# Opening of the attention pass cut to the first two blocks of batch 0, with the other two handed to the background prologue

A Trainium2 kernel in Tile, reviewed for correctness before it was run.

## The reference

~~~python
import numpy as np
import jax
import jax.numpy as jnp
def _softmax(x, axis=-1):
    return jax.nn.softmax(x, axis=axis)
def _gelu(x):
    return jax.nn.gelu(x, approximate=True)
def _silu(x):
    return jax.nn.silu(x)
def _sigmoid(x):
    return jax.nn.sigmoid(x)
def _layernorm(x, axis=-1, eps=1e-05):
    m = jnp.mean(x, axis=axis, keepdims=True)
    v = jnp.var(x, axis=axis, keepdims=True)
    return (x - m) / jnp.sqrt(v + eps)
def _scatter_add(tgt, idx, src, axis=0):
    return tgt.at[idx].add(src)
def _segment_sum(src, seg, n):
    return jax.ops.segment_sum(src, seg, n)
kernel_name = 'mk_adaln_d1_jaxref_r4_254cea'
def setup_inputs(seed: int=0):
    np.random.seed(seed)
    _w = jnp.asarray
    def _L0_attn_setup():
        import jax, jax.numpy as jnp
        import numpy as np
        D = 256
        H = 16
        HD = D // H
        B = 2
        T = 512
        def _apply_rotary(x, rope):
            x1, x2 = (x[..., ::2], x[..., 1::2])
            sin, cos = (rope[..., ::2], rope[..., 1::2])
            return jnp.concatenate([x1 * cos - x2 * sin, x1 * sin + x2 * cos], axis=-1)
        key = jax.random.key(seed)
        k0, k1, k2 = jax.random.split(key, 3)
        s = 1.0 / np.sqrt(D)
        return {'x': jax.random.normal(k0, (B, T, D), dtype=jnp.float32), 'qkv_w': jax.random.normal(k1, (D, 3 * D), dtype=jnp.float32) * s, 'qkv_b': jnp.zeros((3 * D,), dtype=jnp.float32), 'out_w': jax.random.normal(k2, (D, D), dtype=jnp.float32) * s, 'out_b': jnp.zeros((D,), dtype=jnp.float32)}
    _L0_attn_in = _L0_attn_setup()
    def _L0_ffn_setup():
        import jax, jax.numpy as jnp
        import numpy as np
        B, S, H = (1, 512, 256)
        E = 16
        I = 192
        TOPK = 4
        G = 4
        TOPK_G = 2
        SCALE = 2.5
        N_SHARED = 1
        def _route(x, gate_w, gate_bias):
            n = x.shape[0]
            logits = jnp.einsum('nh,eh->ne', x.astype(jnp.float32), gate_w)
            scores = jax.nn.sigmoid(logits)
            sb = scores + gate_bias
            gs = sb.reshape(n, G, E // G)
            group_scores = jnp.sum(jax.lax.top_k(gs, 2)[0], axis=-1)
            _, gidx = jax.lax.top_k(group_scores, TOPK_G)
            gmask = jnp.sum(jax.nn.one_hot(gidx, G, dtype=sb.dtype), axis=1)
            emask = jnp.repeat(gmask, E // G, axis=-1)
            masked = jnp.where(emask > 0, sb, -jnp.inf)
            _, tidx = jax.lax.top_k(masked, TOPK)
            w = jnp.take_along_axis(scores, tidx, axis=1)
            w = w / (jnp.sum(w, axis=-1, keepdims=True) + 1e-20)
            return (tidx, w * SCALE)
        key = jax.random.key(seed)
        ks = jax.random.split(key, 9)
        def rn(k, shape, scale=0.02):
            return jax.random.normal(k, shape, dtype=jnp.float32) * scale
        return dict(hidden_states=jax.random.normal(ks[0], (B, S, H), dtype=jnp.float32), gate_w=rn(ks[1], (E, H)), gate_bias=jax.random.normal(ks[2], (E,), dtype=jnp.float32) * 0.1, w1=rn(ks[3], (E, I, H)), w2=rn(ks[4], (E, H, I)), w3=rn(ks[5], (E, I, H)), ws1=rn(ks[6], (I * N_SHARED, H)), ws2=rn(ks[7], (H, I * N_SHARED)), ws3=rn(ks[8], (I * N_SHARED, H)))
    _L0_ffn_in = _L0_ffn_setup()
    _L0_c = _w((lambda *s: np.random.randn(*s).astype(np.float32) * 0.05)(4, 256))
    _L0_wmod = _w((lambda *s: np.random.randn(*s).astype(np.float32) * 0.05)(256, 6 * 256) * 256 ** (-0.5))
    _d = {'L0_attn_x': _L0_attn_in['x'], 'L0_attn_qkv_w': _L0_attn_in['qkv_w'], 'L0_attn_qkv_b': _L0_attn_in['qkv_b'], 'L0_attn_out_w': _L0_attn_in['out_w'], 'L0_attn_out_b': _L0_attn_in['out_b'], 'L0_ffn_gate_w': _L0_ffn_in['gate_w'], 'L0_ffn_gate_bias': _L0_ffn_in['gate_bias'], 'L0_ffn_w1': _L0_ffn_in['w1'], 'L0_ffn_w2': _L0_ffn_in['w2'], 'L0_ffn_w3': _L0_ffn_in['w3'], 'L0_ffn_ws1': _L0_ffn_in['ws1'], 'L0_ffn_ws2': _L0_ffn_in['ws2'], 'L0_ffn_ws3': _L0_ffn_in['ws3'], 'L0_c': _L0_c, 'L0_wmod': _L0_wmod}
    _x0 = _d['L0_attn_x']
    _d['L0_attn_x'] = jax.random.normal(jax.random.fold_in(jax.random.key(seed), 1), (4, 2048, 256), dtype=_x0.dtype)
    del _x0
    return _d
def reference(L0_attn_x, L0_attn_qkv_w, L0_attn_qkv_b, L0_attn_out_w, L0_attn_out_b, L0_ffn_gate_w, L0_ffn_gate_bias, L0_ffn_w1, L0_ffn_w2, L0_ffn_w3, L0_ffn_ws1, L0_ffn_ws2, L0_ffn_ws3, L0_c, L0_wmod):
    def _L0_attn_ref(x, qkv_w, qkv_b, out_w, out_b):
        import jax, jax.numpy as jnp
        import numpy as np
        D = 256
        H = 16
        HD = D // H
        B = 2
        T = 512
        def _apply_rotary(x, rope):
            x1, x2 = (x[..., ::2], x[..., 1::2])
            sin, cos = (rope[..., ::2], rope[..., 1::2])
            return jnp.concatenate([x1 * cos - x2 * sin, x1 * sin + x2 * cos], axis=-1)
        Bx, Tx, Dm = x.shape
        qkv = (x @ qkv_w + qkv_b).reshape(Bx, Tx, 3, H, HD).transpose(2, 0, 3, 1, 4)
        q, k, v = (qkv[0], qkv[1], qkv[2])
        inv_freq = 1.0 / 10000.0 ** (jnp.arange(0, HD, 2, dtype=jnp.float32) / HD)
        t = jnp.arange(Tx, dtype=jnp.float32)
        freqs = t[:, None] * inv_freq[None, :]
        rope = jnp.concatenate([jnp.sin(freqs), jnp.cos(freqs)], axis=-1)
        q = _apply_rotary(q, rope)
        k = _apply_rotary(k, rope)
        scale = HD ** (-0.5)
        scores = jnp.einsum('bhqd,bhkd->bhqk', q, k) * scale
        causal_mask = jnp.triu(jnp.ones((Tx, Tx), dtype=bool), 1)
        scores = jnp.where(causal_mask, -jnp.inf, scores)
        attn = jax.nn.softmax(scores, axis=-1)
        out = jnp.einsum('bhqk,bhkd->bhqd', attn, v)
        out = out.transpose(0, 2, 1, 3).reshape(Bx, Tx, Dm)
        return out @ out_w + out_b
    def _L0_ffn_ref(hidden_states, gate_w, gate_bias, w1, w2, w3, ws1, ws2, ws3):
        import jax, jax.numpy as jnp
        import numpy as np
        B, S, H = (1, 512, 256)
        E = 16
        I = 192
        TOPK = 4
        G = 4
        TOPK_G = 2
        SCALE = 2.5
        N_SHARED = 1
        def _route(x, gate_w, gate_bias):
            n = x.shape[0]
            logits = jnp.einsum('nh,eh->ne', x.astype(jnp.float32), gate_w)
            scores = jax.nn.sigmoid(logits)
            sb = scores + gate_bias
            gs = sb.reshape(n, G, E // G)
            group_scores = jnp.sum(jax.lax.top_k(gs, 2)[0], axis=-1)
            _, gidx = jax.lax.top_k(group_scores, TOPK_G)
            gmask = jnp.sum(jax.nn.one_hot(gidx, G, dtype=sb.dtype), axis=1)
            emask = jnp.repeat(gmask, E // G, axis=-1)
            masked = jnp.where(emask > 0, sb, -jnp.inf)
            _, tidx = jax.lax.top_k(masked, TOPK)
            w = jnp.take_along_axis(scores, tidx, axis=1)
            w = w / (jnp.sum(w, axis=-1, keepdims=True) + 1e-20)
            return (tidx, w * SCALE)
        b, s, h = hidden_states.shape
        x = hidden_states.reshape(-1, h)
        tidx, tw = _route(x, gate_w, gate_bias)
        n = x.shape[0]
        combine = jnp.zeros((n, E), x.dtype).at[jnp.arange(n)[:, None], tidx].add(tw)
        g = jnp.einsum('nh,eih->nei', x, w1)
        u = jnp.einsum('nh,eih->nei', x, w3)
        hact = jax.nn.silu(g) * u * combine[:, :, None]
        y = jnp.einsum('nei,ehi->nh', hact, w2)
        shared = jnp.einsum('ni,hi->nh', jax.nn.silu(x @ ws1.T) * (x @ ws3.T), ws2)
        return (y + shared).reshape(b, s, h)
    x = L0_attn_x
    mod = (_silu(L0_c) @ L0_wmod).reshape(L0_c.shape[0], 6, 1, -1)
    sa, ca, ga, sb, cb, gb = (mod[:, 0], mod[:, 1], mod[:, 2], mod[:, 3], mod[:, 4], mod[:, 5])
    ga = (2 * (ga >= 0) - 1) * jnp.maximum(jnp.abs(ga), 0.25)
    gb = (2 * (gb >= 0) - 1) * jnp.maximum(jnp.abs(gb), 0.25)
    h = _layernorm(x, axis=-1) * (1 + ca) + sa
    x = x + ga * _L0_attn_ref(h, L0_attn_qkv_w, L0_attn_qkv_b, L0_attn_out_w, L0_attn_out_b)
    h = _layernorm(x, axis=-1) * (1 + cb) + sb
    x = x + gb * _L0_ffn_ref(h, L0_ffn_gate_w, L0_ffn_gate_bias, L0_ffn_w1, L0_ffn_w2, L0_ffn_w3, L0_ffn_ws1, L0_ffn_ws2, L0_ffn_ws3)
    return x
_drawn_inputs = setup_inputs
def setup_inputs(seed=0):
    import zlib
    import numpy as np
    out = dict(_drawn_inputs(seed))
    spreads = {'L0_attn_qkv_b': (0.0, 0.306), 'L0_attn_out_b': (0.0, 0.34)}
    factors = {'L0_ffn_gate_w': 8.0,
     'L0_ffn_gate_bias': 8.0,
     'L0_ffn_w1': 8.0,
     'L0_ffn_w2': 8.0,
     'L0_ffn_w3': 8.0,
     'L0_ffn_ws1': 8.0,
     'L0_ffn_ws2': 8.0,
     'L0_ffn_ws3': 8.0}
    for name, (base, spread) in spreads.items():
        noise = np.random.default_rng([zlib.crc32(name.encode()), seed]).standard_normal(out[name].shape)
        drawn = base * np.exp(spread * noise) if base else spread * noise
        out[name] = jnp.asarray(drawn.astype(out[name].dtype))
    for name, factor in factors.items():
        out[name] = (out[name] * factor).astype(out[name].dtype)
    return out
~~~

## The kernel before

This version passed the check below.

Parts that the change does not touch are left out, as marked.

~~~python
from contextlib import ExitStack
import concourse.bass as bass
import concourse.tile as tile
from concourse import mybir
from concourse.masks import make_causal_mask, make_identity
from concourse._compat import with_exitstack
F32 = mybir.dt.float32
FR = mybir.dt.float32r
BF = mybir.dt.bfloat16
U32 = mybir.dt.uint32
I32 = mybir.dt.int32
AF = mybir.ActivationFunctionType
ALU = mybir.AluOpType
AX = mybir.AxisListType
P = 128
B, T, D = 4, 2048, 256
H, HD = 16, 16
NG = 4
BT = 512
HB = BT // 2
NQ = T // BT
NB = B * NQ
E, I = 16, 192
EW = 2 * 2 * I + 2 * D
N = B * T
TT = 256
TC = TT // P
PHASES = (range(NB - NQ), range(NB - NQ, NB))
ROW = D + 4 + 4 + 8
VG = 4 * (HD + 1) + 16
SCALE = HD**-0.5
EPS = 1e-5
NEG = -1e30
class Budget:
# ... lines 35 to 40 left out
    def has(self, need):
        bank, vector, pool = need
        return bank <= self.bank and (not vector or self.vector > 0) and (not pool or self.pool > 0)
    def take(self, need):
        bank, vector, pool = need
# ... lines 46 to 48 left out
class Background:
# ... lines 50 to 58 left out
    def ready(self):
        if self.queue:
            self.need = next(self.queue[0])
    def pull(self, n=1):
        while n > 0 and self.queue:
            self.budget.take(self.need)
            n -= 1
# ... lines 66 to 71 left out
    def fill(self, n=99):
        while n > 0 and self.queue and self.budget.has(self.need):
            self.pull(1)
            n -= 1
    def drain(self):
        while self.queue:
            self.pull(1)
class Phase:
    def __init__(self, blocks):
# ... lines 81 to 103 left out
):
    nc = tc.nc
    PSUM = bass.MemoryType.PSUM
    EN = mybir.EngineType
    const = ctx.enter_context(tc.tile_pool(name="const", bufs=1))
    dram = ctx.enter_context(tc.tile_pool(name="dram", bufs=1, space=bass.MemoryType.DRAM))
    ident = const.tile([P, P], F32, name="ident")
    make_identity(nc, ident)
    mhalf = const.tile([P, 4], F32, name="mhalf")
    nc.vector.memset(mhalf, -0.5)
    cT = const.tile([P, 2, B], F32, name="cT")
    nc.sync.dma_start(cT, c)
    gwT = const.tile([P, 2, E], F32, name="gwT")
    gbias = const.tile([P, E], F32, name="gbias")
    bef = const.tile([P, E, E], F32, name="bef")
    sml = const.tile([P, 2 + len(PHASES), E], F32, name="sml")
    befb = const.tile([P, E, E], BF, name="befb")
    iota, steps = (sml[:, k, :] for k in range(2))
    iota_p = const.tile([P, 1], F32, name="iota_p")
    nc.gpsimd.iota(iota_p, [[0, 1]], base=0, channel_multiplier=1, allow_small_or_imprecise_dtypes=True)
    earlier = const.tile([P, P], BF, name="earlier")
# ... lines 125 to 129 left out
    ones = const.tile([P, P], BF, name="ones")
# ... lines 131 to 133 left out
    for k, ph in enumerate(phases):
        ph.xs = dram.tile([E * ph.region, ROW], F32, name=f"xs{k}")
        ph.yd = dram.tile([4 * ph.tokens + 2 * ph.pairs * TT, D], F32, name=f"yd{k}")
        ph.first = sml[:, 2 + k, :]
        ph.run = const.tile([P, E], F32, name=f"run{k}")
        ph.name = str(k)
    aside = const.tile([P, 2, TC], F32, name="aside")
# ... lines 141 to 144 left out
    four = const.tile([P, 4], F32, name="four")
# ... lines 146 to 148 left out
    zeros = const.tile([P, ROW], F32, name="zeros")
    mod = const.tile([P, 4, B], F32, name="mod")
    rowd = dram.tile([B, 4 * D], F32, name="rowd")
    def later_constants():
# ... lines 153 to 157 left out
        for ph in phases:
            nc.vector.tensor_copy(ph.run, ph.first)
    x1d = [dram.tile([P, 4 * D], F32, name=f"x1d{n}") for n in range(NB)]
    hTd = [dram.tile([P, 2 * BT], F32, name=f"hTd{n}") for n in range(NB)]
    rowx = const.tile([P, NB, 4, 4], U32, name="rowx")
    between = const.tile([1, 1], F32, name="between")
    def run(gen):
        while True:
            try:
# ... lines 167 to 169 left out
    def normalise(xb, pools, xn, apart=1):
        mv = pools.tile([P, 4, 2], F32, tag="mv", name="mv")
        for t in range(4):
            yield 0, 0.6, 0
            st = pools.tile([P, 6], F32, tag="bst", name="bst")
            nc.vector.bn_stats(st, xb[:, t, :])
            nc.vector.bn_aggr(mv[:, t, :], st)
        yield 0, 0.2, 1.0
        rs = pools.tile([P, 4], F32, tag="rs", name="rs")
# ... lines 179 to 182 left out
        for t in range(4):
            if t % 2 == 0:
                yield 0, 0.9, 0
            nc.vector.tensor_scalar(
                xn[:, t, :], xb[:, t, :], mv[:, t, 0:1], rs[:, t : t + 1], ALU.subtract, ALU.mult
            )
        return xn
    def transposed(rows, to, pools, psum, tag, evict):
        hT = pools.tile([P, 2, BT], F32, tag=to, name=to, bufs=1)
        for k in range(2):
            if k:
                yield 1, 0, 0
            pt = psum.tile([P, BT], F32, tag=tag, name="pt")
# ... lines 196 to 201 left out
    def route(lg, tp, apart):
        sc = tp.tile([P, 4, E], F32, tag="sc", name="sc")
# ... lines 204 to 207 left out
        sb = tp.tile([P, 4, E], F32, tag="sb", name="sb")
# ... lines 209 to 211 left out
        prs = tp.tile([P, 16, 6], F32, tag="prs", name="prs", bufs=1)
# ... lines 213 to 215 left out
        gs = tp.tile([P, 4, 4], F32, tag="gs", name="gs")
        nc.vector.tensor_reduce(gs.rearrange("p t g -> p (t g)"), prs, AX.X, ALU.max)
        yield 0, 0.8, 0
        def ranks(v, k, allowed):
# ... lines 220 to 223 left out
            gt = tp.tile(full, BF, tag=f"gt{k}", name=f"gt{k}", bufs=1)
# ... lines 225 to 227 left out
            eq = tp.tile(full, BF, tag=f"eq{k}", name=f"eq{k}", bufs=1)
# ... lines 229 to 233 left out
            for out, in0, in1, op in todo:
                for t in (slice(0, 2), slice(2, 4)) if k == E else (slice(0, 4),):
                    if k == E:
                        yield 0, 0, 1.1
# ... lines 238 to 241 left out
            rk = tp.tile([P, 4, k], F32, tag=f"rk{k}", name=f"rk{k}")
# ... lines 243 to 245 left out
        am = tp.tile([P, 4, E], BF, tag="am", name="am")
# ... lines 247 to 256 left out
        ch = tp.tile([P, 4, E], F32, tag="ch", name="ch")
        nc.vector.scalar_tensor_tensor(ch, re, 4.0, am, ALU.is_lt, ALU.mult)
        w = tp.tile([P, 4, E], F32, tag="w", name="w")
        nc.vector.tensor_mul(w, ch, sc)
        den = tp.tile([P, 4], F32, tag="den", name="den")
# ... lines 262 to 269 left out
    def send(n, xp, tp, psum, tag, apart=1):
# ... lines 271 to 275 left out
        row = xp.tile([P, 4, ROW], F32, tag="xs", name="row")
        xb = row[:, :, :D]
        nc.sync.dma_start(xb, x1d[n].rearrange("p (t d) -> p t d", d=D))
        if modbs[1] != n // NQ:
            modbs[1] = n // NQ
            modb = tp.tile([P, 2, D], F32, tag="modb", name="modb", bufs=1)
# ... lines 282 to 285 left out
        for _ in range(2 + apart):
            yield 0, 0, 0
        h = yield from normalise(xb, tp, xb, apart)
        for m, op in ((1, ALU.mult), (0, ALU.add)):
            for t in (slice(0, 2), slice(2, 4)):
                yield 0, 0, 1.3
                nc.gpsimd.tensor_tensor(
# ... lines 293 to 302 left out
        lg = psum.tile([P, 4, E], F32, tag=tag, name="lg")
# ... lines 304 to 314 left out
        chb = tp.tile([P, 4, E], BF, tag="chb", name="chb")
# ... lines 316 to 318 left out
        pk = psum.tile([P, 5, E], F32, tag=tag, name="pk")
# ... lines 320 to 324 left out
        for t in range(1, 5):
            for at, width in (((t, 5 - t),) if t < 4 else ((4, 1),)):
                nc.tensor.matmul(
                    to[:, at * E : (at + width) * E],
                    lhsT=ones,
                    rhs=flat[:, : width * E],
# ... lines 331 to 334 left out
        pos = tp.tile([P, 4, E], F32, tag="pos", name="pos")
        nc.vector.tensor_add(pos, pk[:, :4, :], ph.run.unsqueeze(1).to_broadcast([P, 4, E]))
        nc.vector.tensor_add(ph.run, ph.run, pk[:, 4, :])
        yield 0, 0.9, 0
        full = [P, 4, 4, E]
        sel = tp.tile(full, F32, tag="sel", name="sel", bufs=1)
# ... lines 341 to 352 left out
        ):
            yield 0, 1.0, 0
            each = tp.tile(full, F32, tag="each", name="each", bufs=1)
            nc.vector.tensor_mul(each, sel, of)
            if to is None:
                got = tp.tile([P, 4, 4], F32, tag="got", name="got", bufs=1)
# ... lines 359 to 381 left out
    tabs = ctx.enter_context(tc.tile_pool(name="tabs", bufs=1))
    beyond = tabs.tile([P, 1], F32, name="beyond")
    beyondi = tabs.tile([P, 1], I32, name="beyondi")
    def find_tiles(ph):
        pairs = ph.pairs
        def small_tile(name, shape):
            return tabs.tile(shape, F32, tag=name, name=name)
        yield 0, 0.8, 0
        nrow = small_tile("nrow", [P, E])
        nc.vector.tensor_sub(nrow, ph.run, ph.first)
        more = small_tile("more", [P, E, E])
        ntile = small_tile("ntile", [P, E])
# ... lines 394 to 412 left out
        shift = small_tile("shift", [P, E])
        nc.vector.scalar_tensor_tensor(shift, upto, float(TT), ph.run, ALU.mult, ALU.subtract)
        last = small_tile("last", [P, 1])
        nc.vector.tensor_scalar_add(last, upto[:, E - 1 : E], -1.0)
# ... lines 417 to 419 left out
        for c_ in range(2):
            nc.vector.tensor_scalar(which[:, c_ : c_ + 1], iota_p, 2.0, float(c_), ALU.mult, ALU.add)
        at = small_tile("at", [P, 2])
        nc.vector.tensor_scalar(at, which, last, None, ALU.min)
        past = small_tile("past", both)
        nc.vector.tensor_tensor(
            past,
            upto.unsqueeze(1).to_broadcast(both),
            at.unsqueeze(2).to_broadcast(both),
            ALU.is_le,
        )
# ... lines 431 to 442 left out
        nc.vector.tensor_reduce(back, mine, AX.X, ALU.add)
        nc.vector.scalar_tensor_tensor(tab[:, :, 1], at, float(TT), back, ALU.mult, ALU.subtract)
        yield 0, 1.0, 0
        real = small_tile("real", [P, 2])
# ... lines 447 to 456 left out
        tabi = tabs.tile([P, 2, 3], I32, tag="tabi", name="tabi")
        nc.vector.tensor_copy(tabi, tab)
        tabd = dram.tile([pairs, 6], I32, name="tabd" + ph.name)
        nc.sync.dma_start(tabd, tabi[:pairs].rearrange("p c k -> p (c k)"))
        ph.table = tabs.tile([P, pairs, 2, 3], I32, name="table" + ph.name)
# ... lines 462 to 468 left out
        ph.whose = tabs.tile([P, pairs, 2], F32, name="whose" + ph.name)
        nc.vector.tensor_copy(ph.whose, ph.table[:, :, :, 2])
    qd = [dram.tile([2 * NG * P, BT], F32, name=f"qd{n}") for n in range(NB)]
    kd = [dram.tile([2 * NG * P, BT], F32, name=f"kd{n}") for n in range(NB)]
    vd = [dram.tile([P, NG, 4, VG], F32, name=f"vd{n}") for n in range(NB)]
    with ExitStack() as actx:
        acst = actx.enter_context(tc.tile_pool(name="acst", bufs=1))
        kvp = actx.enter_context(tc.tile_pool(name="kv", bufs=3))
        xp = actx.enter_context(tc.tile_pool(name="xa", bufs=1))
        tp = actx.enter_context(tc.tile_pool(name="ta", bufs=2))
        ep = actx.enter_context(tc.tile_pool(name="ea", bufs=4))
        psp = actx.enter_context(tc.tile_pool(name="ps", bufs=3, space=PSUM))
        pop = actx.enter_context(tc.tile_pool(name="po", bufs=1, space=PSUM))
        wps = actx.enter_context(tc.tile_pool(name="wps", bufs=1, space=PSUM))
        actx.enter_context(tc.manual_schedule(engines={EN.PE, EN.Activation, EN.DVE, EN.Pool}))
        idb = acst.tile([P, P], BF, name="idb")
        nc.vector.tensor_copy(idb, ident)
        mask = acst.tile([P, 4, P], BF, name="mask")
# ... lines 487 to 489 left out
        pick = acst.tile([P, P], BF, name="pick")
# ... lines 491 to 494 left out
        for n in range(2):
            t_ = acst.tile([P, 4, 4, 2 + NQ], F32, name=f"mparts{n}")
            nc.gpsimd.memset(t_, NEG)
            mparts.append(t_)
            t_ = acst.tile([P, 4, P], BF, name=f"mb{n}")
            nc.gpsimd.memset(t_, 0.0)
            mbs.append(t_)
        wqkv = acst.tile([P, 2, 3 * D], F32, name="wqkv")
        bqkv = acst.tile([P, 3 * D], F32, name="bqkv")
        rp = acst.tile([P, T // P, 2, 2, HD // 2], F32, name="rp")
        wo = acst.tile([P, 2, D], F32, name="wo")
        ob = acst.tile([P, D], F32, name="ob")
# ... lines 507 to 509 left out
            for g in range(NG):
                nc.gpsimd.memset(vh[:, g, :, :, 0:1], 1.0)
            return t_, vh
        va_new, vh = values(acst.tile([P, NG, 4, VG], F32, name="va"))
        def store(n, cols, high, low, queues):
            for c_ in range(4):
                to = (qd, kd)[c_ // 2][n].rearrange("(h part d) t -> part h d t", part=4, d=HD)
                to = to[:, 8 * (c_ % 2) : 8 * (c_ % 2) + 8]
                for part in range(4):
                    of = (high, low, *((high, low) if c_ < 2 else (low, high)))[part]
                    queues[part % 2].dma_start(to[part][:, :, cols], of[:, c_, :].bitcast(F32))
        def opening():
            full = [P, 2 * H, 2, HD // 2]
            xbs = [xp.tile([P, 4, D], F32, tag=tag, name="xb") for tag in ("xp", "xf")]
            xbs += [tp.tile([P, 4, D], F32, tag="atok", name="xb") for _ in range(2)]
            wm = kvp.tile([P, 2, 6 * D], F32, tag="kt", name="wm")
            wms = wmod.rearrange("(k p) n -> p k n", p=P)
            def fetch(n):
                nc.sync.dma_start(
                    xbs[n], x[n * BT : (n + 1) * BT, :].rearrange("(t p) d -> p t d", p=P)
                )
            nc.sync.dma_start(wm[:, :, : 2 * D], wms[:, :, : 2 * D])
            fetch(0)
            nc.sync.dma_start(wqkv, qkv_w.rearrange("(k p) n -> p k n", p=P))
            nc.sync.dma_start(bqkv, qkv_b.partition_broadcast(P))
            nc.sync.dma_start(rp, rope)
            for n in range(1, NQ):
                fetch(n)
            nc.sync.dma_start(wm[:, :, 2 * D :], wms[:, :, 2 * D :])
            sg = acst.tile([P, 2, B], F32, name="sg")
            nc.scalar.activation(sg, cT, AF.Sigmoid)
            nc.vector.tensor_mul(sg, sg, cT)
            def modulation():
                pm = wps.tile([P, 4, B], F32, tag="w", name="pm")
                for m in range(4):
                    for k in range(2):
                        nc.tensor.matmul(
                            pm[:, m, :],
# ... lines 548 to 554 left out
            def gate(g):
                sign = tp.tile([B, D], F32, tag="garow", name="sign", bufs=1)
                nc.vector.tensor_scalar(sign, g, 0.0, 2.0, ALU.is_ge, ALU.mult)
                nc.vector.tensor_scalar_add(sign, sign, -1.0)
                mag = tp.tile([B, D], F32, tag="obg", name="mag", bufs=1)
# ... lines 560 to 563 left out
            def modulation_rows():
                rows = xp.tile([B, 4, D], F32, tag="xs", name="rows")
                for m in range(2):
                    pr = wps.tile([B, 2, D], F32, tag="w", name="pr")
# ... lines 568 to 581 left out
            def turned(n):
                def evict(to, pt, k):
                    nc.scalar.activation(
                        to, pt, AF.Identity, bias=mod[:, k, 0:1], scale=mod[:, 2 + k, 0:1]
                    )
                hTs[n] = run(
                    transposed(xbs[n], ("hT", "hT2", "aT")[n % 3], tp, pop, "po", evict)
                )
            def project(i):
                n, t = divmod(i, 4)
                if t == 0:
                    if n % 3:
                        t_ = kvp.tile([P, T // P, VG], F32, tag="vg", name="v0")
# ... lines 595 to 597 left out
                ps = psp.tile([P, 2, BT], F32, tag="s", name="first")
                for to, cols in ((ps[:, 0], slice(0, 2 * D)), (ps[:, 1, :D], slice(2 * D, 3 * D))):
                    for k in range(2):
                        nc.tensor.matmul(
# ... lines 602 to 607 left out
                qk = ep.tile([P, 2, BT], F32, tag="e", name="qk0")
# ... lines 609 to 617 left out
            def rotate(i):
# ... lines 619 to 622 left out
                for s, eng in enumerate((nc.gpsimd, nc.vector)):
                    r_ = tp.tile(full, F32, tag=f"r{s}", name=f"r{s}", bufs=1)
# ... lines 625 to 634 left out
            def split(i):
                n, t = divmod(i, 4)
                xr = rots.pop(i)
                if t == 0:
                    t_ = kvp.tile([P, 2, T], FR, tag="kt", name="hl")
                    hls[n] = t_.rearrange("p k (c t) -> p k c t", t=BT)
                pt = wps.tile([P, 4, P], F32, tag="w", name="ptq")
                for c_ in range(4):
                    nc.tensor.transpose(
                        pt[:, c_, :],
                        xr[:, 8 * c_ : 8 * c_ + 8, :].rearrange("p h d -> p (h d)"),
                        ident,
                    )
                high, low = hls[n][:, 0], hls[n][:, 1]
                cols = slice(t * P, (t + 1) * P)
                nc.scalar.copy(high[:, :, cols], pt)
                whole = tp.tile([P, 4, P], F32, tag="whole", name="whole", bufs=1)
                nc.scalar.copy(whole, pt)
                nc.gpsimd.tensor_tensor(
                    low[:, :, cols], whole, high[:, :, cols].bitcast(F32), ALU.subtract
                )
                if t == 3:
                    store(n, slice(0, BT), high, low, (nc.sync, nc.scalar))
            run(normalise(xbs[0], tp, xbs[0]))
            modulation()
            turned(0)
            run(normalise(xbs[1], tp, xbs[1]))
            project(0)
            project(1)
            rotate(0)
            project(2)
            for i in range(4 * NQ):
                n, t = divmod(i, 4)
                if i + 1 < 4 * NQ:
                    rotate(i + 1)
                if t == 0 and n + 1 < NQ:
                    turned(n + 1)
                if i + 3 < 4 * NQ:
                    project(i + 3)
                split(i)
                if t == 1 and n + 2 < NQ:
                    run(normalise(xbs[n + 2], tp, xbs[n + 2]))
                if i == 6:
                    modulation_rows()
                yield i
        def prologue(n):
            b, qb = divmod(n, NQ)
            yield 0, 0, 0
            xb = xp.tile([P, 4, D], F32, tag="xp", name="xb")
            nc.sync.dma_start(xb, x[n * BT : (n + 1) * BT, :].rearrange("(t p) d -> p t d", p=P))
            for _ in range(3):
                yield 0, 0, 0
            xn = yield from normalise(xb, tp, xb)
            yield 1, 0, 0
            def evict(to, pt, k):
                nc.scalar.activation(
                    to,
# ... lines 692 to 699 left out
            def high_low(t, pt):
                if t % 2 == 0:
                    parts_[0] = tuple(
                        tp.tile([P, 4, HB], FR, tag=name, name=name, bufs=1)
                        for name in ("high", "low")
                    )
                cols = slice(t % 2 * P, (t % 2 + 1) * P)
                nc.scalar.copy(parts_[0][0][:, :, cols], pt)
                whole = tp.tile([P, 4, P], F32, tag="whole", name="whole", bufs=1)
                nc.scalar.copy(whole, pt)
                return cols, whole
            def lower(cols, whole, high, low):
                nc.gpsimd.tensor_tensor(
                    low[:, :, cols], whole, high[:, :, cols].bitcast(F32), ALU.subtract
                )
            def halved(half, high, low):
                store(n, slice(half * HB, (half + 1) * HB), high, low, (nc.sync, nc.sync))
            for t in range(4):
                lT = [hT[:, k, t * P : (t + 1) * P] for k in range(2)]
                yield 1, 0.7, 0
                pq = wps.tile([P, BT], F32, tag="w", name="pq")
# ... lines 721 to 724 left out
                qk = tp.tile([P, 2 * D], F32, tag="qk", name="qk", bufs=1)
# ... lines 726 to 732 left out
                pv = wps.tile([P, D], F32, tag="w", name="pv")
# ... lines 734 to 745 left out
                for s in range(2):
                    yield 0, 0, 1.3
                    r_ = tp.tile(full, F32, tag=f"r{s}", name=f"r{s}", bufs=1)
# ... lines 749 to 760 left out
                pt = wps.tile([P, 4, P], F32, tag="w", name="ptq")
# ... lines 762 to 767 left out
                cols, whole = high_low(t, pt)
                high, low = parts_[0]
                rest = (cols, whole, high, low)
            yield 0, 0, 1.3
            lower(*rest)
# ... lines 773 to 775 left out
        PIECES = 48
        qts, kts, vas = {}, {}, {}
        units = [[(n, g)] for n in range(NQ) for g in range(NG)]
        for n in range(NQ, NB, NQ):
            for pair in ((1, 2), (0, 3)):
                units += [[(n + k, g) for k in pair] for g in range(NG)]
        def pairs(rows, g):
            return rows[2 * g * P : (2 * g + 2) * P, :].rearrange("(q p) t -> p q t", p=P)
        def load(u):
            qt = kvp.tile([P, 2, 2, BT], FR, tag="qt", name="qt")
            for k, (n, g) in enumerate(units[u]):
                nc.sync.dma_start(qt[:, k].bitcast(F32), pairs(qd[n], g))
                qts[n, g] = qt[:, k]
            b, qb = divmod(n, NQ)
            kt = kvp.tile([P, 2, T], FR, tag="kt", name="kt")
            va = kvp.tile([P, T // P, VG], F32, tag="vg", name="vg")
            for kb in range(qb + 1):
# ... lines 793 to 796 left out
                nc.sync.dma_start(va[:, 4 * kb : 4 * kb + 4, :], vd[m][:, g])
            for n, g in units[u]:
                kts[n, g], vas[n, g] = kt, va
        mts, turns = {}, []
        def row_max(n, g):
# ... lines 802 to 806 left out
            for q in range(2):
                def scores(ps, t, key, width, to, start=True, stop=True):
                    for half in range(2):
                        rows = slice(64 * half, 64 * half + 64)
                        nc.tensor.matmul(
                            ps[:, half, to : to + width],
# ... lines 813 to 821 left out
                for kb in range(qb):
                    for t in range(4):
                        yield 0, 1.15, 0
                        ps = psp.tile([P, 2, BT], F32, tag="s", name="ps")
# ... lines 826 to 828 left out
                ps = psp.tile([P, 2, BT], F32, tag="s", name="ps")
# ... lines 830 to 846 left out
                for t in range(1, 4):
                    yield 0, 0.15 + 0.27 * t, 0
                    ps = psp.tile([P, 2, BT], F32, tag="s", name="ps")
# ... lines 850 to 852 left out
            negm = tp.tile([P, 2, 2, 4], F32, tag="negm", name="negm")
# ... lines 854 to 866 left out
        def max_rows(n, g, mb):
            yield 0, 0, 0
            yield 1, 0, 0
            pm = wps.tile([P, 2, BT], BF, tag="w", name="pmx")
            for t in range(4):
                nc.tensor.transpose(pm[:, 0, t * P : (t + 1) * P], mb[:, t, :], idb)
            mt = tp.tile([P, BT], BF, tag="mt", name="mt", bufs=3)
# ... lines 874 to 878 left out
        def divided(n, g, osb):
            yield 0, 0, 0
            yield 1, 0.7, 0
            if g == 0:
                while len(atoks) > 1:
                    ends.pull(1)
                atoks[n] = tp.tile([P, 4, D], F32, tag="atok", name="atok")
            pt = wps.tile([P, 4, P], F32, tag="w", name="pot")
# ... lines 887 to 889 left out
            rl = tp.tile([P, 4, 4], F32, tag="rl", name="rl")
# ... lines 891 to 900 left out
        def finish(n):
            b = n // NQ
            yield 0, 0, 0
            if gates.get("batch") != b:
                gates["batch"] = b
                garow = tp.tile([P, D], F32, tag="garow", name="garow", bufs=1)
                nc.sync.dma_start(garow, rowd[b, :D].partition_broadcast(P))
                wog = tp.tile([P, 2, D], F32, tag="wog", name="wog", bufs=1)
# ... lines 909 to 911 left out
                obg = tp.tile([P, D], F32, tag="obg", name="obg", bufs=1)
# ... lines 913 to 915 left out
            xb = xp.tile([P, 4, D], F32, tag="xf", name="xb")
            nc.sync.dma_start(xb, x[n * BT : (n + 1) * BT, :].rearrange("(t p) d -> p t d", p=P))
            yield 1, 0, 0
            def evict(to, pt, k):
                nc.scalar.copy(to, pt)
            aT = yield from transposed(atoks[n], "aT", tp, wps, "w", evict)
            atoks.pop(n)
            halves = (slice(0, 2), slice(2, 4))
            for t in halves:
                yield 0, 0, 1.3
                nc.gpsimd.tensor_tensor(
                    xb[:, t], xb[:, t], obg.unsqueeze(1).to_broadcast([P, 2, D]), ALU.add
                )
            for t2 in range(2):
                yield 1, 0.7, 0
                ps = wps.tile([P, 2, D], F32, tag="w", name="pj")
                for t in range(2):
                    at = (2 * t2 + t) * P
                    for k in range(2):
                        nc.tensor.matmul(
                            ps[:, t, :],
                            lhsT=aT[:, k, at : at + P],
                            rhs=wog[:, k, :],
                            start=(k == 0),
                            stop=(k == 1),
                        )
                nc.vector.tensor_add(xb[:, halves[t2]], xb[:, halves[t2]], ps)
            nc.sync.dma_start(x1d[n], xb.rearrange("p t d -> p (t d)"))
            if phase_of[n] is phases[0]:
                after.add(send(n, xp, tp, wps, "w"))
                finished.append(n)
                if len(finished) == len(phases[0].blocks):
                    after.add(find_tiles(phases[0]))
        budget = Budget()
        ahead, maxes, after_max, over, ends, after = (Background(budget) for _ in range(6))
        for i in opening():
            if i == 4 * NQ - 6:
                load(0)
                load(1)
                maxes.add(row_max(*units[0][0]))
            if i >= 4 * NQ - 2:
                maxes.pull(2)
        maxes.drain()
        after_max.drain()
        later_constants()
        nc.sync.dma_start(wo, out_w)
        nc.sync.dma_start(ob, out_b.partition_broadcast(P))
        nc.gpsimd.memset(zeros, 0.0)
        nc.gpsimd.memset(zeros[:, D : D + 4], -1.0)
        def heads():
            for ph in phases:
                for e in range(E):
                    yield 0, 0, 0
                    yield 0, 0, 0
                    yield 0, 0, 0.1
                    nc.gpsimd.memset(zeros[:, 0:1], 0.0)
                    nc.sync.dma_start(
                        ph.xs[e * ph.region : e * ph.region + TT, :].rearrange(
                            "(p t) d -> p t d", p=P
                        ),
                        zeros.unsqueeze(1).to_broadcast([P, TC, ROW]),
                    )
        after.add(heads())
        for n in range(NQ, NB, NQ):
            for k in (1, 2, 0, 3):
                ahead.add(prologue(n + k))
        need, starts = [], [0]
        order = [n + k for n in range(NQ, NB, NQ) for k in (1, 2, 0, 3)]
        for u, unit in enumerate(units):
            b, qb = divmod(unit[-1][0], NQ)
            blocks = [b * NQ + k for k in range(qb + 1)]
            need.append(max([order.index(n) + 1 for n in blocks if n in order] + [0]))
            starts.append(starts[-1] + sum(4 * (n % NQ + 1) for n, g in unit))
        marks = [(0, 0)]
        for u in range(len(units)):
            step = starts[u - 1] - (starts[u - 1] - starts[u - 2]) // 3 if u > 1 else 0
            if need[u] > marks[-1][1]:
                marks.append((step, need[u]))
        def due(at):
            for (a0, v0), (a1, v1) in zip(marks, marks[1:]):
                if at <= a1:
                    return int(-(-PIECES * (v0 + (v1 - v0) * (at - a0) / (a1 - a0)) // 1))
            return PIECES * marks[-1][1]
        def weigh(step):
            n, g, k_, nkt, off, es, va = step
            if k_ == 0:
                pos_[0] = pop.tile([P, BT], F32, tag="po", name="po")
# ... lines 1003 to 1011 left out
            if k_ == nkt - 1:
                over.drain()
                osb = tp.tile([P, BT], F32, tag="osb", name="osb", bufs=1)
                nc.scalar.copy(osb, po)
                over.add(divided(n, g, osb))
        pos_ = [None]
        at = 0
        held = None
        for u, unit in enumerate(units):
# ... lines 1021 to 1027 left out
            left = 0
            if u + 1 < len(units):
                left = max_pieces(units[u + 1])
                for n, g in units[u + 1]:
                    maxes.add(row_max(n, g))
            drawn = 0
            def draw(upto):
                nonlocal drawn
                want = min(left, -(-left * upto // sum(share)))
                n = min(int(want - drawn), 1 if want - drawn < 3 else 2)
                maxes.pull(n)
                drawn += n
            for s_, (n, g, k_, nkt, off) in enumerate(steps_):
                if k_ == 0:
                    while (n, g) not in mts:
                        after_max.pull(1)
                    qt, kt, va, mt = (of.pop((n, g)) for of in (qts, kts, vas, mts))
                if s_ == len(steps_) - len(steps_) // 3 and u + 2 < len(units):
                    ahead.pull(need[u + 2] * PIECES - ahead.pulled)
                    load(u + 2)
                es = [ep.tile([P, 2, BT], F32, tag="e", name="e") for q in range(2)]
                sts = [psp.tile([P, 2, BT], F32, tag="s", name="st") for q in range(2)]
                for q in range(2):
                    for h_ in range(2):
                        rows = slice(64 * h_ + 32 * q, 64 * h_ + 32 * q + 32)
                        nc.tensor.matmul(
                            sts[q][:, h_, off:], lhsT=pick[rows, :], rhs=mt[rows, off:],
                            start=True, stop=False,
                        )
                for q in range(2):
                    for h_ in range(2):
                        rows = slice(64 * h_, 64 * h_ + 64)
                        nc.tensor.matmul(
                            sts[q][:, h_, off:],
# ... lines 1062 to 1084 left out
                held = (n, g, k_, nkt, off, es, va)
                at += 1
                part = (BT - off) / BT
                budget.step(1.6 + 2.2 * part, (1.6 if k_ < nkt - 4 else 0.8) + 2.2 * part)
                over.fill(1)
                after_max.fill(1)
                ends.fill(2)
                if due(at) > ahead.pulled + 8:
                    ahead.pull(due(at) - ahead.pulled - 8)
                ahead.fill(due(at) - ahead.pulled)
                after.fill(3)
            maxes.drain()
        weigh(held)
        for rest in (over, ends, after):
            rest.drain()
    wp = ctx.enter_context(tc.tile_pool(name="wexp", bufs=4))
    xp = ctx.enter_context(tc.tile_pool(name="xm", bufs=2))
    tp = ctx.enter_context(tc.tile_pool(name="tm", bufs=2))
    hp = ctx.enter_context(tc.tile_pool(name="hm", bufs=3))
    lp = ctx.enter_context(tc.tile_pool(name="late", bufs=1))
    banks = ctx.enter_context(tc.tile_pool(name="banks", bufs=8, space=PSUM))
    ctx.enter_context(tc.manual_schedule(engines={EN.PE, EN.Activation, EN.DVE, EN.Pool}))
    wsh = hp.tile([P, EW], F32, name="wsh", bufs=1)
    nc.sync.dma_start(wsh, w_all[E])
    gbs = hp.tile([P, B, D], F32, name="gbs", bufs=1)
    for b in range(B):
        nc.sync.dma_start(gbs[:, b, :], rowd[b, 3 * D :].partition_broadcast(P))
    def bank(name, shape=(P, 2 * TT)):
        return banks.tile(list(shape), F32, tag="b", name=name)
# ... lines 1114 to 1117 left out
    issued = []
    def entry(ph, i, c_, k, high):
        with ExitStack() as s_:
            if issued:
                s_.enter_context(tc.issue_after(issued[-1].ins))
            return nc.sync.value_load(
                ph.table[0:1, i, c_, k : k + 1], min_val=0, max_val=high
            )
    def load(m):
        ph, i = pairs[m]
        wt = wp.tile([P, 2, EW], F32, tag="wt", name="wt")
        xt = xp.tile([P, 2, TC, ROW], F32, tag="xt", name="xt", bufs=5)
# ... lines 1130 to 1139 left out
    def turn(m):
        xt = xts[m].rearrange("p c t r -> p (c t) r")
        xT = tp.tile([P, 2, 2 * TT], F32, tag="xT", name="xT")
# ... lines 1143 to 1153 left out
    def gate_up(wt, xT, cols):
        ps = bank("gu")
        for k in range(2):
            for c_ in range(2):
                nc.tensor.matmul(
                    ps[:, c_ * TT : (c_ + 1) * TT],
                    lhsT=wt[:, c_, k * 2 * I + cols : k * 2 * I + cols + P],
                    rhs=xT[:, k, c_ * TT : (c_ + 1) * TT],
                    start=(k == 0 and c_ == 0),
                    stop=(k == 1),
                    skip_group_check=True,
# ... lines 1165 to 1170 left out
    def inner_a(wt, xT):
        g, u = gate_up(wt, xT, 0), gate_up(wt, xT, P)
        ha = hp.tile([P, 2 * TT], F32, tag="ha", name="ha")
        silu_mul(ha, g, u)
        return ha
    def inner_b(wt, xT):
        gu = gate_up(wt, xT, 2 * P)
        hb = hp.tile([P, TT], F32, tag="hb", name="hb")
        for half in range(2):
            cols = slice(half * TT, (half + 1) * TT)
            silu_mul(hb[64 * half : 64 * half + 64, :], gu[:64, cols], gu[64:, cols])
        return hb
    def outer(wt, ha, hb):
# ... lines 1184 to 1195 left out
        for t in range(2):
            for half in range(2):
                rows = slice(64 * half, 64 * half + 64)
                nc.tensor.matmul(
                    pss[half][:, t, :],
# ... lines 1201 to 1207 left out
    def give(m, ha, hb):
# ... lines 1209 to 1211 left out
        here = tp.tile(full, F32, tag="here", name="here")
# ... lines 1213 to 1224 left out
        ):
            each = tp.tile(full, F32, tag=f"is{k}", name=f"is{k}")
            nc.vector.tensor_mul(each, here, of)
            got = tp.tile([P, 2, TC], F32, tag=f"of{k}", name=f"of{k}")
# ... lines 1229 to 1232 left out
        to = tp.tile([P, 2, TC], U32, tag="to", name="to")
        there = tp.tile([P, 2, TC], F32, tag="there", name="there")
# ... lines 1235 to 1241 left out
        yt = hp.tile([P, 2 * TC, D], F32, tag="yt", name="yt")
# ... lines 1243 to 1261 left out
    def fetch(n):
        hT = xp.tile([P, 2, BT], F32, tag="hTs", name="hTs")
        nc.sync.dma_start(hT.rearrange("p k t -> p (k t)"), hTd[n])
        base = xp.tile([P, 4, D], F32, tag="base", name="base", bufs=5)
# ... lines 1266 to 1268 left out
    def collect(n):
        ph = phase_of[n]
        at = 4 * (n - ph.blocks[0]) * BT
        yg = xp.tile([P, 4, 4, D], F32, tag="yg", name="yg")
        nc.sync.dma_start(
            yg.rearrange("p t j d -> p t (j d)"),
            ph.yd[at : at + 4 * BT, :].rearrange("(t p j) d -> p t (j d)", p=P, j=4),
        )
        results[n] = yg
    def shared(n, hT):
# ... lines 1279 to 1291 left out
        ha = hp.tile([P, BT], F32, tag="sha", name="sha", bufs=1)
# ... lines 1293 to 1298 left out
        hb = hp.tile([P, HB], F32, tag="shb", name="shb", bufs=1)
        parts = []
        for half in range(2):
            rows = slice(64 * half, 64 * half + 64)
            cols = slice(half * HB, (half + 1) * HB)
            nc.scalar.activation(hb[rows, :], gu[:64, cols], AF.Sigmoid)
            parts.append((hb[rows, :], gu[:64, cols], gu[64:, cols]))
# ... lines 1306 to 1315 left out
        y = hp.tile([P, 4, D], F32, tag="sy", name="sy", bufs=1)
# ... lines 1317 to 1323 left out
    def combine(n):
        yg, base = results.pop(n), bases.pop(n)
        for t in (slice(0, 2), slice(2, 4)):
            yield 0, 0, 0
            nc.vector.tensor_add(yg[:, t, :2], yg[:, t, :2], yg[:, t, 2:])
# ... lines 1329 to 1337 left out
    def back():
        yield 0, 0, 0
        hT = fetch(0)
        collect(0)
        for n in range(NB):
            now, hT = hT, None
            if n + 1 < NB:
                yield 0, 0, 0
                hT = fetch(n + 1)
# ... lines 1347 to 1360 left out
    for m in range(end + 1):
        def other(k):
            if m < split:
                late.pull((3, 2, 2)[k])
            else:
                rest.pull((5, 3, 4)[k])
        if m == split + 1:
            rest.add(back())
# ... lines 1369 to 1393 left out
    with tc.If(more_tiles > 0):
        issued.clear()
        for m in range(end, len(pairs)):
# ... lines 1397 to 1400 left out
            give(m, ha, hb)
        for n in range(NB):
            hT = fetch(n)
            collect(n)
# ... lines 1405 to 1417 left out
def kernel(**inputs):
# ... lines 1419 to 1453 left out
    args = [
        nc.dram_tensor(k, a.shape, mybir.dt.from_np(a.dtype), kind="ExternalInput").ap()
        for k, a in arrays.items()
    ]
    args.append(nc.dram_tensor("out", (B * T, D), F32, kind="ExternalOutput").ap())
# ... lines 1459 to 1463 left out
~~~

## The change

The opening used to normalise, project, rotate and split all four blocks of batch 0 before attention could start. This version does that only for the first `FIRST = 2` blocks and queues the remaining two as ordinary `prologue` pieces that fill gaps in the attention steps. The first units are loaded as soon as block 0 is stored, block 0's high and low parts are stored in two halves, and the modulation rows, which are needed only at the first `finish`, move behind the opening's loop.

~~~diff
--- before.py
+++ after.py
@@ -517,12 +517,12 @@
                 to = to[:, 8 * (c_ % 2) : 8 * (c_ % 2) + 8]
                 for part in range(4):
                     of = (high, low, *((high, low) if c_ < 2 else (low, high)))[part]
                     queues[part % 2].dma_start(to[part][:, :, cols], of[:, c_, :].bitcast(F32))
+        FIRST = 2
         def opening():
             full = [P, 2 * H, 2, HD // 2]
             xbs = [xp.tile([P, 4, D], F32, tag=tag, name="xb") for tag in ("xp", "xf")]
-            xbs += [tp.tile([P, 4, D], F32, tag="atok", name="xb") for _ in range(2)]
             wm = kvp.tile([P, 2, 6 * D], F32, tag="kt", name="wm")
             wms = wmod.rearrange("(k p) n -> p k n", p=P)
             def fetch(n):
                 nc.sync.dma_start(
@@ -532,9 +532,9 @@
             fetch(0)
             nc.sync.dma_start(wqkv, qkv_w.rearrange("(k p) n -> p k n", p=P))
             nc.sync.dma_start(bqkv, qkv_b.partition_broadcast(P))
             nc.sync.dma_start(rp, rope)
-            for n in range(1, NQ):
+            for n in range(1, FIRST):
                 fetch(n)
             nc.sync.dma_start(wm[:, :, 2 * D :], wms[:, :, 2 * D :])
             sg = acst.tile([P, 2, B], F32, name="sg")
             nc.scalar.activation(sg, cT, AF.Sigmoid)
@@ -652,32 +652,32 @@
                 nc.scalar.copy(whole, pt)
                 nc.gpsimd.tensor_tensor(
                     low[:, :, cols], whole, high[:, :, cols].bitcast(F32), ALU.subtract
                 )
-                if t == 3:
-                    store(n, slice(0, BT), high, low, (nc.sync, nc.scalar))
+                if n == 0 and t % 2:
+                    at = slice((t - 1) * P, (t + 1) * P)
+                    store(n, at, high[:, :, at], low[:, :, at], (nc.sync, nc.sync))
+                elif t == 3:
+                    store(n, slice(0, BT), high, low, (nc.sync, nc.sync))
             run(normalise(xbs[0], tp, xbs[0]))
             modulation()
             turned(0)
             run(normalise(xbs[1], tp, xbs[1]))
             project(0)
             project(1)
             rotate(0)
             project(2)
-            for i in range(4 * NQ):
+            for i in range(4 * FIRST):
                 n, t = divmod(i, 4)
-                if i + 1 < 4 * NQ:
+                if i + 1 < 4 * FIRST:
                     rotate(i + 1)
-                if t == 0 and n + 1 < NQ:
+                if t == 0 and n + 1 < FIRST:
                     turned(n + 1)
-                if i + 3 < 4 * NQ:
+                if i + 3 < 4 * FIRST:
                     project(i + 3)
                 split(i)
-                if t == 1 and n + 2 < NQ:
-                    run(normalise(xbs[n + 2], tp, xbs[n + 2]))
-                if i == 6:
-                    modulation_rows()
                 yield i
+            modulation_rows()
         def prologue(n):
             b, qb = divmod(n, NQ)
             yield 0, 0, 0
             xb = xp.tile([P, 4, D], F32, tag="xp", name="xb")
@@ -948,14 +948,12 @@
                     after.add(find_tiles(phases[0]))
         budget = Budget()
         ahead, maxes, after_max, over, ends, after = (Background(budget) for _ in range(6))
         for i in opening():
-            if i == 4 * NQ - 6:
+            if i == 3:
                 load(0)
                 load(1)
-                maxes.add(row_max(*units[0][0]))
-            if i >= 4 * NQ - 2:
-                maxes.pull(2)
+        maxes.add(row_max(*units[0][0]))
         maxes.drain()
         after_max.drain()
         later_constants()
         nc.sync.dma_start(wo, out_w)
@@ -975,13 +973,16 @@
                         ),
                         zeros.unsqueeze(1).to_broadcast([P, TC, ROW]),
                     )
         after.add(heads())
+        for n in range(FIRST, NQ):
+            ahead.add(prologue(n))
         for n in range(NQ, NB, NQ):
             for k in (1, 2, 0, 3):
                 ahead.add(prologue(n + k))
         need, starts = [], [0]
-        order = [n + k for n in range(NQ, NB, NQ) for k in (1, 2, 0, 3)]
+        order = [n for n in range(FIRST, NQ)]
+        order += [n + k for n in range(NQ, NB, NQ) for k in (1, 2, 0, 3)]
         for u, unit in enumerate(units):
             b, qb = divmod(unit[-1][0], NQ)
             blocks = [b * NQ + k for k in range(qb + 1)]
             need.append(max([order.index(n) + 1 for n in blocks if n in order] + [0]))
~~~

## The check

The check is the build for the chip, then a run in the instruction-level simulator with its race detector on. The run must end, and the outputs must be finite and agree with the reference within bounds. The ways it can end:

A. it passes
B. a data race: two accesses to the same memory (SBUF, PSUM or DRAM) that nothing orders, a PSUM bank conflict among them
C. a semaphore race: a wait that different increments can meet, or an increment or clear that is not ordered with a wait and can change what the wait sees
D. deadlock or hang: instructions wait on each other for ever, whether the build finds the cycle, the simulator stops, or the run times out
E. NaN or inf turns up in an output or on the way
F. wrong values: finite, but they differ from the reference by more than the check allows
G. a read of memory that was never written or still holds another tile's data, or an access out of bounds
H. the build refuses the kernel: no space, an operand or instruction that the hardware rules do not allow, or a check of the builder such as low-precision accumulation
I. the chip stops the program with an error

## The review, before the run

The riskiest area is the order in which rotating slots are claimed, because both the early loads and `modulation_rows()` moved relative to the splits.

**Tag `kt` of `kvp` (bufs=3).** Three kinds of tile share it: `wm`, the `hl` tile made in `split` at `t == 0`, and the `kt` of each `load`. None overrides `bufs`. With the new code the first writes come in this order:
1. `wm`, by the first DMA of `opening`: slot A. Its columns from `2 * D` on are fetched for `modulation_rows`, so it is held until that function's matmuls have run.
2. `hls[0]`, at `split(0)`: slot B. It is released once the stores at `t == 1` and `t == 3` finish.
3. `kt` of `load(0)`, at `i == 3`: slot C. It is held until unit (0,0) has been processed, after the opening.
4. `kt` of `load(1)`, also at `i == 3`: it takes B when block 0's stores are done. It is held until unit (0,1) has been processed.
5. `hls[1]`, at `split(4)`: it needs a fourth slot.

A is the only slot that could come free, and its last reader is `modulation_rows()`, now called after the loop, behind `split(7)`. B and C wait for attention work that is later still.

**Whether the engines can get round this.** The first write of `hls[1]` is `nc.scalar.copy(high[:, :, cols], pt)` on ScalarE, and `manual_schedule` keeps PE, Activation, DVE and Pool in code order. The `pt` it reads is a `wps` tile of tag `w`, bufs=1. While the copy waits, `pt` cannot be released, so the transposes of `split(5)` cannot start. The `pr` tile of `modulation_rows` uses that same single `w` slot and comes after those transposes on PE.

The cycle is: `hls[1]` waits for `wm`, `wm` waits for `modulation_rows`, `modulation_rows` waits for the `w` bank and for PE order, and those wait for the copy into `hls[1]`. Sync is not under the manual schedule, but tiles of one tag are first written in code order, so `hls[1]` cannot go ahead of `load(1)`.

**The old order for comparison.** `modulation_rows()` ran at `i == 6`, and the loads came at `i == 10`. By then `wm`, `hls[0]` and `hls[1]` were finished or finishing. Two loads plus `hls[2]` filled three slots, and `hls[3]` at `split(12)` followed the release of `hls[2]` after `split(11)`. That fitted.

**Checked and found safe**
- `vg`: `v0` of block 1 (`project(4)`, at `i == 1`) plus two loads makes three tiles for three slots.
- `qt`: two loads, three slots.
- Data for `load(0)` and `load(1)`: both are block 0 units, `units[0]` and `units[1]`. The stores of `qd[0]` and `kd[0]` are emitted by `split(3)`, before the yield of 3, and DRAM tile tracking orders the reads behind them.
- Half stores: `at = slice((t - 1) * P, (t + 1) * P)` covers 0:256 and 256:512, and `high[:, :, at]` has the matching width.
- `xbs` has two entries, and only indices 0 and 1 are fetched, normalised and turned.
- `atok` and `aT` lose their opening users, which only relaxes them.
- Blocks 2 and 3: `order` begins with them, so `need` is 1 for units 8 to 11 and 2 for units 12 to 15. `ahead.pull(need[u + 2] * PIECES - ahead.pulled)` runs before `load(u + 2)`.
- `rowd` is still written before the first `finish` reads it.
- Numerics: blocks 2 and 3 use the `prologue` path that already serves the other batches.

The place that deserves the least trust is `if i == 3: load(0); load(1)` together with `modulation_rows()` behind the loop. Four tiles must be live in three slots, and the one release that would help lies behind the blocked instruction. The build's scheduler should report this as a deadlock over slots.

Chances: A 6%, B 1%, C 1%, D 87%, E 0.5%, F 1.5%, G 1%, H 1.5%, I 0.5%.

Forecast: D

## The result

The version deadlocked.

~~~text
DeadlockException: Deadlock detected!
Tile xb_2366 (needed by I-2367, InstDMACopy from kernel.py::684) is waiting for a slot of tag 'xp' of pool 'xa' (bufs=1); all of that tag's slots are held by xb_718.
Tile xb_2831 (needed by I-2832, InstDMACopy from kernel.py::917) is waiting for a slot of tag 'xf' of pool 'xa' (bufs=1); all of that tag's slots are held by xb_1682.
Tile ptq_530 (needed by I-531, InstMatmult from kernel.py::643) is waiting for a slot of tag 'w' of pool 'wps' (bufs=1); all of that tag's slots are held by ptq_516.
Tile hl_515 (needed by I-521, InstTensorCopy from kernel.py::650) is waiting for a slot of tag 'kt' of pool 'kv' (bufs=3); all of that tag's slots are held by kt_491, kt_497, wm_244.
Tile qt_958 (needed by I-959, InstDMACopy from kernel.py::787) is waiting for a slot of tag 'qt' (without tag= or offset=, a tile's tag is its name) of pool 'kv' (bufs=3); all of that tag's slots are held by qt_489, qt_495, qt_799.
Tile vg_961 (needed by I-963, InstDMACopy from kernel.py::797) is waiting for a slot of tag 'vg' (without tag= or offset=, a tile's tag is its name) of pool 'kv' (bufs=3); all of that tag's slots are held by vg_492, vg_498, vg_802.
If the tiles on a line above must be live at the same time, raise bufs= for their tag or give some of them another tag.
  line 1460, in kernel: with tile.TileContext(nc) as tc:
~~~

## The repair

A later version passed the same check. Against the failing version:

~~~diff
--- before.py
+++ after.py
@@ -669,20 +669,21 @@
             for i in range(4 * FIRST):
                 n, t = divmod(i, 4)
                 if i + 1 < 4 * FIRST:
                     rotate(i + 1)
                 if t == 0 and n + 1 < FIRST:
                     turned(n + 1)
                 if i + 3 < 4 * FIRST:
                     project(i + 3)
                 split(i)
+                if i == 3:
+                    modulation_rows()
                 yield i
-            modulation_rows()
         def prologue(n):
             b, qb = divmod(n, NQ)
             yield 0, 0, 0
             xb = xp.tile([P, 4, D], F32, tag="xp", name="xb")
             nc.sync.dma_start(xb, x[n * BT : (n + 1) * BT, :].rearrange("(t p) d -> p t d", p=P))
             for _ in range(3):
                 yield 0, 0, 0
             xn = yield from normalise(xb, tp, xb)
             yield 1, 0, 0
~~~

## Why

The fault is the place of `modulation_rows()` relative to the early loads, in a tag with three slots. `wm`, the `hl` tile of `split` and the `kt` tile of `load` all use `tag="kt"` of `kvp`, opened with `bufs=3`.

In the failing version the claimants come in this code order:

1. `wm_244`, at the top of `opening`.
2. The `hl` tile of block 0, at `split(0)`.
3. `kt_491` and `kt_497`, from `load(0)` and `load(1)` after the yield of 3.
4. `hl_515`. With `FIRST = 2` there are only two `hl` tiles, made at `split(0)` and `split(4)`. This one is numbered after both loads, so it belongs to `split(4)`.

`modulation_rows()` comes later still, after `split(7)`.

Block 0's `hl` tile is absent from the list of holders, so its stores finished and its slot went to a load. That leaves `kt_491`, `kt_497` and `wm_244` holding all three slots when `hl_515` asks.

- The two `kt` tiles serve attention units whose code follows the opening.
- `wm` was fetched in two parts. The columns from `2 * D` on fit the gate and row products of `modulation_rows`, so `wm` lives until that call.

The first write of `hl_515` is I-521 at line 650, `nc.scalar.copy(high[:, :, cols], pt)`. Its source is `ptq_516`, in the only slot of tag `w` of `wps`. While I-521 waits, `ptq_516` cannot be released.

`ptq_530` comes next in code order. It is the next `pt` of `split`, at `split(5)`, and its first transpose (line 643) waits for that slot.

`modulation_rows` is behind `ptq_530`. Its `pr` tile uses the same `w` slot, and PE, Activation, DVE and Pool are under `manual_schedule`, so its matmuls cannot go ahead. The ring closes: `hl_515` needs `wm_244` released, that needs `modulation_rows`, that needs `w`, and `w` needs I-521.

The lines about `xp`, `xf`, `qt` and `vg` are consequences. All four waiting tiles are numbered far above `hl_515`, and the instructions that need them (lines 684, 917, 787 and 797) are DMAs issued from Sync, which is not among the engines in code order. Sync therefore ran ahead until each tag was full. The repair touches none of these tags, and the run passes.

The repair moves one call. `modulation_rows()` now runs at `i == 3`, after `split(3)` and before the yield that triggers the loads. The last readers of `wm` then stand in code ahead of `load(0)`, `load(1)` and `split(4)`. The slots of `wm` and of block 0's `hl` tile both come free without help from later work, and three tiles remain: two `kt` and `hl_515`. This removes the cycle and does not merely quiet the check; the whole check, values included, passed.

Other changed lines stayed as they were in the passing version: the half stores of block 0, the all-Sync queues, the `xbs` list of two, `order`, and the prologues of blocks 2 and 3. They are not the fault. The early loads stayed too, so they do no harm with the call at `i == 3`.

The evidence leaves some things open. The body of `modulation_rows` is mostly left out, so its reading of `wm` is inferred from the fetch, the list of holders and the repair. Keeping the late call and giving `wm` a tag of its own, or raising `bufs` for `kt`, was not run, and whether SBUF has room is not shown. A call between the loads and `split(4)` should also serve by the same argument, but was not run.

## On a chip

The build refuses the program, so nothing reached a chip. The same orders enforced with semaphores could never be met, which is one of the hang causes that the Trainium skill's page "Debugging Trainium Hangs" lists (an unsatisfiable set of dependencies or waits); this rests on that page and the code, and was not run.

## The review in hindsight

The review was right in cause and letter. The deciding step was listing every claimant of `kt` in first-write order across functions, ending in "`hls[1]`, at `split(4)`: it needs a fourth slot", and then asking where the last reader of each holder stands: "its last reader is `modulation_rows()`, now called after the loop, behind `split(7)`".

It went on to ask whether any engine could get round the block. It named the one-slot `w` bank and the code order of PE. The tool's line with `ptq_530` waiting on `ptq_516` confirms the bank; the code order is read from `manual_schedule`. The holders `kt_491`, `kt_497` and `wm_244` are the three it predicted, with block 0's `hl` tile already released.

It also worked out why the earlier order fitted. The repair keeps the loads at `i == 3` and moves only the call. No real flaw shows in the argument.

## What to carry to other kernels

When a load is moved earlier or a consumer later, list all tiles that share its tag, in first-write order across every function, and mark where each holder's last reader stands in the code. If the next claimant outnumbers the slots and no holder's last reader can run before that claimant's first write, the build deadlocks. Code order on an engine is one link that can hold a reader back; check also whether that reader passes through a one-slot PSUM tag whose tile the blocked instruction must read. In a long deadlock report, start from the waiter that is earliest in code; the lines for later DMAs may be only work that ran ahead.
